# A change to a kernel

A Trainium2 kernel in raw Bass. Each change is traced through the code before it is run; then its result is given, and at the end why.

## The inputs

From the reference program:

~~~python
kernel_name = 'mk_prb_d1_jaxref_r8_c0c512'
~~~

The reference program's inputs, by name, type and shape:

~~~text
L0_attn_hidden_states: float32 [2, 512, 512]
L0_attn_qkv_w: float32 [12288, 512]
L0_attn_out_w: float32 [512, 4096]
L0_attn_gate_w: float32 [4096, 512]
L0_attn_norm_w: float32 [4096]
L0_ffn_W_base: float32 [512, 512]
L0_ffn_b_base: float32 [512]
L0_ffn_W_router: float32 [8, 512]
L0_ffn_A: float32 [8, 16, 512]
L0_ffn_B: float32 [8, 512, 16]
~~~

## The kernel

This version passes the check below. Parts that the changes do not touch are left out, as marked.

~~~python
from contextlib import ExitStack
import concourse.bass as bass
from concourse import mybir
F32 = mybir.dt.float32
F32R = mybir.dt.float32r
ALU = mybir.AluOpType
ACT = mybir.ActivationFunctionType
AX = mybir.AxisListType
P = 128
BATCH, SEQ, HID = 2, 512, 512
HEADS, D = 32, 128
KC = HID // P
TB = SEQ // P
NTB = BATCH * TB
GH = 2
GROUPS = HEADS // GH
# ... lines 17 to 21 left out
SGS = HEADS // 4
STEPS = 8
UNITS = 8
V1, V2, QK1, QK2, G23, QK3, QK0, G01 = range(UNITS)
# ... lines 26 to 44 left out
SLOPES = tuple(2.0 ** (-8.0 / HEADS * (h + 1)) * (1.0 - 1 / (32 - 1 + 1e-5) + 1e-5) for h in range(HEADS))
# ... lines 46 to 61 left out
def build(nc, x, w_chunks, norm_w, a_router, b_base, slopes, out):
    x_tok = x.rearrange("b (t p) c -> p (b t) c", p=P)
    out_tok = out.rearrange("b (t p) c -> p (b t) c", p=P)
    near_dram = nc.dram_tensor("near_dram", (HEADS, P, 2 * P), F32, kind="Internal").ap()
    hw_dram = nc.dram_tensor("hw_dram", (P, NTB * P), F32, kind="Internal").ap()
    ctx = ExitStack()
    with ctx:
        def sb(name, shape, dt=F32, at=ctx):
            return at.enter_context(nc.sbuf_tensor(name, shape, dt))
# ... lines 71 to 77 left out
        with ExitStack() as early:
            near = [sb(f"near{i}", [P, HEADS // 2, 2 * P], at=early) for i in range(2)]
        c_hi = sb("c_hi", [P, 4, 2, SEQ], F32R)
        c_lo = sb("c_lo", [P, 4, 2, SEQ], F32R)
        acc = sb("acc", [P, NTB, HID])
# ... lines 83 to 94 left out
        slope = sb("slope", [P, HEADS])
        far = sb("far", [P, 2, HEADS])
        norm = sb("norm", [P, HEADS])
        half_norm = sb("half_norm", [P, HEADS])
        norm_now = sb("norm_now", [P, 4])
        minus_half = sb("minus_half", [P, 6 * NTB])
        rs = sb("rs", [P, 4, NTB])
        q_hi, q_lo, k_hi, k_lo, q_last, k_last, y = ([None] * BATCH for _ in range(7))
# ... lines 103 to 111 left out
        with ExitStack() as before:
            x_t = sb("x_t", [P, KC, BATCH, SEQ], at=before)
            diff = sb("diff", [P, 2 * P], at=before)
            ar = sb("ar", [P, KC, ER + EXPERTS], at=before)
# ... lines 116 to 120 left out
            h_keep = sb("h_keep", [P, NTB, ER + EXPERTS], at=before)
            rank, hot1, hot2, sm = (sb(f"sm{i}", [P, NTB, EXPERTS], at=before) for i in range(4))
            top1, top2, pick, gap = (sb(f"sm1_{i}", [P, NTB], at=before) for i in range(4))
            stats = sb("stats", [P, NTB, 6], at=before)
            mean_var = sb("mean_var", [P, NTB, 2], at=before)
        with ExitStack() as within:
            v_hi, v_lo, v_last = ({} for _ in range(3))
# ... lines 128 to 139 left out
        with ExitStack() as after:
            hw_hi = sb("hw_hi", [P, NTB * P], F32R, after)
            hw_lo = sb("hw_lo", [P, NTB * P], F32R, after)
# ... lines 143 to 145 left out
        t_raw = acc[:, :, :].rearrange("p (k c) n -> p k c n", c=2)
        hw_t = acc[:, 0:2, :].rearrange("p a n -> p (a n)")
# ... lines 148 to 157 left out
        turn = [score[:, 0, :], score[:, 1, :], att, outp]
# ... lines 159 to 161 left out
        x_in = [sem(f"x_in{t}") for t in range(NTB)]
# ... lines 163 to 168 left out
        consts, diff_made, near_made, ln = sem("consts"), sem("diff_made"), sem("near_made"), sem("ln")
        pow_ready, pow_done, xn_ready, turned = sem("pow_ready"), sem("pow_done"), sem("xn_ready"), sem("turned")
        xh_done, xl_done, xt_done = sem("xh_done"), sem("xl_done"), sem("xt_done")
        first_whi, first_qlo, first_wlo, first_ready = sem("first_whi"), sem("first_qlo"), sem("first_wlo"), sem("first_ready")
# ... lines 173 to 177 left out
        combos, wohi, wolo = sem("combos"), sem("wohi"), sem("wolo")
        whi = {j: sem(f"whi{j}") for j in range(1, 5)}
        wlo = {j: sem(f"wlo{j}") for j in range(1, 5)}
        m_done = {m: sem(f"m{m}_done") for m in range(1, 8)}
        m1_copied, u2_made, u2_copied, u3_copied = sem("m1_copied"), sem("u2_made"), sem("u2_copied"), sem("u3_copied")
        c22_made, c12_made = sem("c22_made"), sem("c12_made")
        silued = {c: sem(f"silued_{c}") for c in "pqrx"}
        high = {c: sem(f"high_{c}") for c in "pqrx"}
        free = {c: sem(f"free_{c}") for c in "pqrx"}
        tab_made = sem("tab_made")
        s01, s23, mask01, mask23 = sem("s01"), sem("s23"), sem("mask01"), sem("mask23")
        phi01_done, phi2_done, plo01_done, plo2_done = sem("phi01_done"), sem("phi2_done"), sem("plo01_done"), sem("plo2_done")
        att_ready, squared, summed, gated_done = sem("att_ready"), sem("squared"), sem("summed"), sem("gated_done")
        ghi_done, glo_done, out_ready, acc_done = sem("ghi_done"), sem("glo_done"), sem("out_ready"), sem("acc_done")
        hwhi_done, hwlo_done, bthi_done, btlo_done = sem("hwhi_done"), sem("hwlo_done"), sem("bthi_done"), sem("btlo_done")
        rms_ready, result_done, scaled = sem("rms_ready"), sem("result_done"), sem("scaled")
        e_ready, e_added, part_done = sem("e_ready"), sem("e_added"), sem("part_done")
        root_done = [sem(f"root_done{b}") for b in range(BATCH)]
        last_out, last_done = sem("last_out"), sem("last_done")
        block = ctx.enter_context(nc.Block())
        def piece(w, j):
            return {1: w[:, 0, :], 2: w[:, 3:6, :], 3: w[:, 1:3, :], 4: w[:, 6, :]}[j]
        def piece_source(i, j):
            r = raw[RAW_OF[i] % 2]
            return {1: r[:, 0, :], 2: combo[:, 0:3, :], 3: r[:, 1:4:2, :], 4: combo[:, 3, :]}[j]
        def v_part(tile, i):
            return tile[:, 0:2, :].rearrange("p t n -> p (t n)") if i == V1 else tile[:, 2, :]
        @block.sync
        def _(sp):
            def load_rows(slot, first, second):
                for r, q in enumerate((first, second)):
                    sp.dma_start(raw[slot][:, 2 * r:2 * r + 2, :], w_chunks[bass.ds(q, 1)].rearrange("a p (c n) -> (a p) c n", c=2)).then_inc(raw_in[slot], 16)
            def load_v(slot, half, first, second, step):
                for r, (q, by) in enumerate(((first, step), (second, 3))):
                    sp.dma_start(raw[slot][:, 2 * r:2 * r + 2, :], w_chunks[bass.ds(q, 2, by)][:, :, half * 256:half * 256 + 256].rearrange("a p n -> p a n")).then_inc(raw_in[slot], 16)
            def load_base(slot, first, second):
                for c, q in enumerate((first, second)):
                    sp.dma_start(raw[slot][:, c:4:2, :], w_chunks[bass.ds(q, 1)].rearrange("a p (r n) -> (a p) r n", r=2)).then_inc(raw_in[slot], 16)
            def load_near(head):
                at_least(sp, mask01, 4 * head)
                at_least(sp, mask23, 4 * head)
# ... lines 219 to 227 stand in the diff
            load_rows(1, 4, 7)
            sp.dma_start(ar[:], a_router).then_inc(ar_in, 16)
            sp.dma_start(slope[:], slopes.rearrange("(a h) -> a h", a=1).to_broadcast([P, HEADS])).then_inc(slope_in, 16)
            sp.dma_start(norm[:], norm_w).then_inc(norm_in, 16)
            sp.wait_ge(first_qlo, 1)
# ... lines 233 to 242 stand in the diff
                unit_taken(g, V1)
                load_rows(0, 20 * g + 5, 20 * g + 6)
                unit_taken(g, V2)
                load_rows(1, 20 * g + 10, 20 * g + 12)
                load_near(4 * g + 1)
                unit_taken(g, QK1)
                load_rows(0, 20 * g + 8, 20 * g + 9)
                unit_taken(g, QK2)
                load_rows(1, 20 * g + 13, 20 * g + 17)
                if first:
                    sp.wait_ge(hwt_done, 2)
                    sp.dma_start(hw_dram, hw_t).then_inc(hw_out, 16)
                sp.wait_ge(wolo, 2 * g + 1)
                load_rows(0, 20 * g + 15, 20 * g + 16)
                unit_taken(g, G23)
                if final:
                    load_base(1, FFN_W[0], FFN_W[2])
                else:
                    load_rows(1, 20 * g + 20, 20 * g + 22)
                load_near(4 * g + 2)
                unit_taken(g, QK3)
                if final:
                    sp.wait_ge(hw_out, 16)
                    sp.dma_start(raw[0][:, :, :].rearrange("p a n -> p (a n)"), hw_dram).then_inc(raw_in[0], 16)
                    sp.wait_ge(hwlo_done, 1)
                    sp.dma_start(raw[0][:, 0:2, :], w_chunks[FFN_B:FFN_B + 1].rearrange("a p (c n) -> (a p) c n", c=2)).then_inc(raw_in[0], 16)
                    sp.wait_ge(btlo_done, 1)
                load_rows(0, 20 * g + 18, 20 * g + 19)
                unit_taken(g, QK0)
                if final:
                    load_base(1, FFN_W[1], FFN_W[3])
                else:
                    load_rows(1, 20 * g + 23, 20 * g + 27)
                load_near(4 * g + 3)
                if not final:
                    sp.wait_ge(wolo, 2 * g + 2)
                    load_v(0, 0, 20 * g + 21, 20 * g + 31, 3)
                    unit_taken(g, G01)
                    load_v(1, 1, 20 * g + 21, 20 * g + 31, 3)
                    load_near(4 * g + 4)
# ... lines 283 to 288 left out
            for b in range(BATCH):
                sp.wait_ge(s23, 2 * STEPS * SGS - 2 + 2 * b)
                for t in range(TB):
                    sp.dma_start(y[b][:, t, :], x_tok[:, b * TB + t, :]).then_inc(y_in[b][t // 2], 16)
            for t in (0, 1, 2, 3, 4, 5, 6, 7):
# ... lines 294 to 300 left out
                if t < NTB - 1:
                    sp.dma_start(out_tok[:, t, :], acc[:, t, :]).then_inc(stored, 16)
            for i in range(2):
                cols = slice(256 * i, 256 * i + 256)
                sp.wait_ge(last_done, TB + i)
                sp.dma_start(out_tok[:, NTB - 1, cols], acc[:, NTB - 1, cols]).then_inc(stored, 16)
            sp.wait_ge(stored, 16 * (NTB + 1))
        @block.gpsimd
        def _(pool):
# ... lines 310 to 325 left out
            def weights(g):
                def combine(i):
                    n = unit(g, i)
                    r = raw[RAW_OF[i] % 2]
                    pool.wait_ge(raw_in[RAW_OF[i] % 2], weights_in(g, i))
                    for j in (2, 4):
                        at_least(pool, whi[j], n)
                        at_least(pool, wlo[j], n)
                    pool.tensor_tensor(combo[:, 0, :], r[:, 2, :], r[:, 3, :], ALU.add).then_inc(combos, 1)
                    pool.tensor_tensor(combo[:, 2, :], r[:, 0, :], r[:, 2, :], ALU.subtract).then_inc(combos, 1)
                    pool.wait_ge(combos, 4 * n + 1)
                    pool.tensor_tensor(combo[:, 1, :], combo[:, 0, :], r[:, 0, :], ALU.subtract).then_inc(combos, 1)
                    pool.wait_ge(combos, 4 * n + 3)
                    pool.tensor_tensor(combo[:, 3, :], r[:, 1, :], combo[:, 1, :], ALU.subtract).then_inc(combos, 1)
                def low(i, j):
                    n = unit(g, i)
                    pool.wait_ge(whi[j], n + 1)
                    pool.tensor_tensor(piece(w_lo[i % 2], j), piece_source(i, j), piece(w_hi[i % 2], j).bitcast(F32),
                                       ALU.subtract).then_inc(wlo[j], 1)
                return combine, low
            def body(g, first=False, final=False):
                combine, low = weights(g)
# ... lines 348 to 368 left out
                def part_result(t):
# ... lines 370 to 376 left out
                    pool.tensor_tensor(acc[:, TB + t, :], acc[:, TB + t, :], y[1][:, t, :], ALU.add).then_inc(part_done, 1)
# ... lines 378 to 384 left out
                if final:
                    low(V2, 3)
                    low(V2, 4)
                    combine(QK1)
# ... lines 389 to 394 left out
                    combine(QK2)
# ... lines 396 to 400 left out
                    combine(G23)
# ... lines 402 to 406 left out
                    combine(QK3)
# ... lines 408 to 412 left out
                    combine(QK0)
# ... lines 414 to 419 left out
                    combine(G01)
# ... lines 421 to 442 left out
                combine(QK1)
# ... lines 444 to 449 left out
                combine(QK2)
# ... lines 451 to 455 left out
                combine(G23)
                low(G23, 3)
                out_low(0)
                low(G23, 2)
                low(G23, 4)
                add_square(2)
                combine(QK3)
                low(QK3, 1)
                low(QK3, 3)
                low(QK3, 2)
                low(QK3, 4)
                low(QK0, 1)
                add_square(3)
                combine(QK0)
                low(QK0, 2)
                low(QK0, 4)
                low(QK0, 3)
                combine(G01)
                low(G01, 1)
                low(G01, 2)
                add_square(4)
                low(G01, 4)
                add_square(5)
                low(G01, 3)
                out_low(1)
                add_square(6)
                combine(NEXT + V1)
                low(NEXT + V1, 1)
                low(NEXT + V1, 3)
                low(NEXT + V1, 2)
                low(NEXT + V1, 4)
                low(NEXT + V2, 1)
                combine(NEXT + V2)
                add_square(7)
                low(NEXT + V2, 2)
            combine, low = weights(0)
            power(1, slice(0, 2))
            power(2, slice(2, TB))
            pool.wait_ge(first_qlo, 1)
            pool.wait_ge(first_whi, 2)
            pool.tensor_tensor(first_lo[:, 0, 2:4], raw[0][:, 2:4, :], first_hi[:, 0, 2:4].bitcast(F32), ALU.subtract).then_inc(first_wlo, 1)
# ... lines 497 to 512 stand in the diff
                body(g)
# ... lines 514 to 522 stand in the diff
            def units(g):
                def copy_m1(i):
                    n = unit(g, i)
                    act.wait_ge(m_done[1], n + 1)
                    at_least(act, free["x"], n)
                    copy(xs[:], bp).then_inc(m1_copied, 1)
                def copy_u2(i):
                    n = unit(g, i)
                    act.wait_ge(u2_made, n + 1)
                    at_least(act, c12_made, n)
                    copy(ys[:], bq).then_inc(u2_copied, 1)
                def copy_u3(i):
                    n = unit(g, i)
                    act.wait_ge(m_done[7], n + 1)
                    copy(xs[:], bq).then_inc(u3_copied, 1)
                def made(i, c):
                    n = unit(g, i)
                    if c in "pq":
                        act.wait_ge(m_done[2 if c == "p" else 4], n + 1)
                    else:
                        act.wait_ge(c22_made if c == "x" else c12_made, n + 1)
                def silu(i, c):
                    cols = slice(0, SEQ if i == V1 or (i != V2 and ROW[c] == 0) else 256 if i == V2 else K_COLS)
                    made(i, c)
                    act.activation(banks[c][:, cols], banks[c][:, cols], ACT.Silu).then_inc(silued[c], 1)
                def scored(i, b):
                    s = 2 * (HEAD_OF[i] - 1) + b
                    at_least(act, s23, 2 * (STEPS * g + s) + 2)
                def whole(i, c):
                    b = COL[c]
                    if i == V2:
                        made(i, c)
                        at_least(act, att_ready, STEPS * (g - 1) + 4 * ROW[c] + 2 + b + 1)
                        act.activation(v_last[ROW[c], b][:], banks[c][:, 256:512], ACT.Silu)
                    elif ROW[c] == 1:
                        made(i, c)
                        scored(i, b)
                        act.activation(k_last[b][:], banks[c][:, K_COLS:], ACT.Silu)
                    else:
                        act.wait_ge(silued[c], ev(g, i) + 1)
                        scored(i, b)
# ... lines 564 to 578 left out
                def weight(i, j):
                    n = unit(g, i)
                    if j in (1, 3):
                        act.wait_ge(raw_in[RAW_OF[i] % 2], weights_in(g, i))
                    else:
                        act.wait_ge(combos, 4 * n + (3 if j == 2 else 4))
                    used = n if i == QK1 else n - 1
                    for m in {1: (1,), 2: (5, 7), 3: (2, 4), 4: (3,)}[j]:
                        at_least(act, m_done[m], used)
                    copy(piece(w_hi[i % 2], j), piece_source(i, j)).then_inc(whi[j], 1)
                return copy_m1, copy_u2, copy_u3, silu, whole, hi, gate, weight
            def body(g, first=False, final=False):
# ... lines 591 to 616 left out
                def scale_part(t):
                    act.wait_ge(root_done[1], 1)
                    act.wait_ge(acc_done, 16 * g + TB + t + 1)
                    copy(acc[:, TB + t, :], acc[:, TB + t, :], scale=rs[:, 1, TB + t:TB + t + 1]).then_inc(scaled, 1)
# ... lines 621 to 942 left out
                silu(QK0, "q")
                gated_hi(6)
                whole(QK0, "q")
                hi(QK0, "q")
                whole(QK0, "x")
                weight(NEXT + V1, 1)
                probs01(7)
                hi(QK0, "x")
                probs2(7)
                weight(NEXT + V1, 3)
                silu(QK0, "r")
                weight(NEXT + V1, 2)
                whole(QK0, "r")
                weight(NEXT + V1, 4)
                hi(QK0, "r")
                copy_m1(G01)
                weight(NEXT + V2, 1)
                squares(7)
                copy_u2(G01)
                copy_u3(G01)
                weight(NEXT + V2, 2)
                gate(G01, "x")
                gated_hi(7)
                gate(G01, "q")
                gate(G01, "p")
                weight(NEXT + V2, 3)
            copy_m1, copy_u2, copy_u3, silu, whole, hi, gate, weight = units(0)
            act.wait_ge(diff_made, 2)
            def nears(heads):
                for h in heads:
                    act.activation(near[h // 16][:, h % 16, :], diff[:], ACT.Exp, scale=SLOPES[h]).then_inc(near_made, 1)
            def turned_in(t):
                return turn[t % 4].rearrange("p (c n) -> p c n", c=KC)
            def tokens_hi(t):
                tok = slice(t % TB * P, t % TB * P + P)
                act.wait_ge(turned, t + 1)
                if t < TB:
                    copy(b_hi[:, 0:2, :, tok].rearrange("p a c n -> p (a c) n"), turned_in(t)).then_inc(xh_done, 1)
                else:
                    copy(b12_hi[:, :, tok], turned_in(t)[:, 0:2, :])
# ... lines 983 to 992 stand in the diff
            def first_k(b):
# ... lines 994 to 999 stand in the diff
                act.wait_ge(first_ready, TB * b + 3 + h)
                act.activation(tanh_g[:, 2 * h + b, :], first_bank[2 + h], ACT.Tanh, scale=0.5).then_inc(first_gate, 1)
            def combo_hi(k, made):
                act.wait_ge(made, 1)
                copy(c_hi[:, k], t_raw[:, k]).then_inc(t_hi_done, 1)
            def keep_h(k):
# ... lines 1006 to 1061 stand in the diff
            body(SGS - 1, final=True)
        @block.vector
        def _(dve):
            done = [0]
            def link(ins):
                done[0] += 1
                ins.then_inc(ln, 1)
                dve.wait_ge(ln, done[0])
            def refine(k, cols, last=None):
                v, y_, a, b = (rs[:, i, cols] for i in range(4))
                dve.wait_ge(pow_done, k)
                link(dve.tensor_tensor(a, y_, y_, ALU.mult))
                link(dve.scalar_tensor_tensor(out=b, in0=a, scalar=-0.5, in1=v, op0=ALU.mult, op1=ALU.mult))
                root = dve.scalar_tensor_tensor(out=y_, in0=b, scalar=1.5, in1=y_, op0=ALU.add, op1=ALU.mult)
                if last is None:
                    link(root)
                else:
                    root.then_inc(last, 1)
            def units(g):
                def make_u2(i):
                    n = unit(g, i)
                    dve.wait_ge(m_done[6], n + 1)
                    dve.wait_ge(m1_copied, n + 1)
                    dve.tensor_tensor(bq, bq, xs[:], ALU.add).then_inc(u2_made, 1)
                def make_c22(i):
                    n = unit(g, i)
                    dve.wait_ge(m_done[5], n + 1)
                    dve.wait_ge(u3_copied, n + 1)
                    dve.tensor_tensor(xs[:], br, xs[:], ALU.add).then_inc(c22_made, 1)
                def make_c12(i):
                    n = unit(g, i)
                    dve.wait_ge(m_done[3], n + 1)
                    dve.wait_ge(u2_copied, n + 1)
                    dve.tensor_tensor(br, br, ys[:], ALU.add).then_inc(c12_made, 1)
                def lo(i, c):
                    dve.wait_ge(high[c], ev(g, i) + 1)
                    if i in (V1, V2):
                        part, of = v_part(v_lo[ROW[c], COL[c]], i), v_part(v_hi[ROW[c], COL[c]], i)
                    else:
                        part, of = ((q_lo, q_hi) if ROW[c] == 0 else (k_lo, k_hi))
                        part, of = part[COL[c]][:], of[COL[c]][:]
                    dve.tensor_tensor(part, banks[c][:, 0:part.shape[-1]], of.bitcast(F32), ALU.subtract).then_inc(free[c], 1)
                return make_u2, make_c22, make_c12, lo
            def make_far(H):
                dve.wait_ge(near_in, 16 * H + 16)
                for i in range(2):
                    dve.tensor_scalar(table[:, (2 + i) * P:(3 + i) * P], table[:, P:2 * P],
                                      far[:, i, bass.ds(H, 1)], None, ALU.mult).then_inc(tab_made, 1)
            def body(g, first=False, final=False):
# ... lines 1111 to 1123 left out
                def far_of(h):
                    make_far(4 * g + h)
# ... lines 1126 to 1164 left out
                def experts(a):
                    return a[:].unsqueeze(2).to_broadcast([P, NTB, EXPERTS])
# ... lines 1167 to 1195 left out
                def add_out(t):
# ... lines 1197 to 1201 left out
                    tile = acc[:, TB * (t // TB % 2) + t % TB, :]
                    if first and t == 0:
                        dve.wait_ge(hw_out, 16)
                    if first and t < NTB:
# ... lines 1206 to 1208 left out
                def add_base(i, c):
# ... lines 1210 to 1217 left out
                    else:
                        dve.wait_ge(part_done if b else result_done, TB)
                        to = acc[:, TB * b + 2:TB * b + TB]
# ... lines 1221 to 1232 left out
                def mean_square(b, n):
                    cols = slice(TB * b, TB * b + TB)
                    dve.wait_ge(rms_ready, n + 1)
                    dve.tensor_scalar(rs[:, 0, cols], score23[:, cols], 1.0 / (HEADS * D), EPS, ALU.mult, ALU.add).then_inc(pow_ready, 1)
                def inverse_root(b, n):
                    refine(4 + n, slice(TB * b, TB * b + TB), root_done[b])
                def combined(t, of, more, cols=slice(0, HID)):
                    return dve.scalar_tensor_tensor(out=acc[:, t, cols], in0=of, scalar=rs[:, 1, t:t + 1], in1=more, op0=ALU.mult, op1=ALU.add)
                def result(t):
                    dve.wait_ge(root_done[0], 1)
                    dve.wait_ge(acc_done, 16 * g + NTB + t + 1)
# ... lines 1244 to 1247 left out
                    combined(t, acc[:, t, :], y[0][:, t, :]).then_inc(result_done, 1)
                def last_result(t):
# ... lines 1250 to 1253 left out
                    for i, cols in enumerate((slice(0, 256), slice(256, HID)) if t == TB - 1 else (slice(0, HID),)):
                        dve.wait_ge(last_out, t + i + 1)
                        combined(TB + t, (bq if cols.start else last_bank[t])[:, cols], acc[:, TB + t, cols], cols).then_inc(last_done, 1)
# ... lines 1257 to 1500 left out
                probs_lo01(5)
                gated_lo(4)
                probs_lo2(5)
                far_of(3)
                lo(QK3, "q")
                add_out(6)
                lo(QK3, "r")
                mask(6, 0)
                mask(6, 1)
                gate_att(5)
                mask(6, 2)
                make_u2(QK0)
                mask(6, 3)
                probs_lo01(6)
                add_out(7)
                gated_lo(5)
                probs_lo2(6)
                make_c22(QK0)
                lo(QK0, "p")
                gate_att(6)
                mask(7, 0)
                gated_lo(6)
                mask(7, 1)
                lo(QK0, "q")
                mask(7, 2)
                mask(7, 3)
                make_c12(QK0)
                add_out(8)
                probs_lo01(7)
                probs_lo2(7)
                lo(QK0, "x")
                far_of(4)
                add_out(9)
                lo(QK0, "r")
                make_u2(G01)
                gate_att(7)
                add_out(10)
                make_c22(G01)
                add_out(11)
                gated_lo(7)
            for e in range(EXPERTS):
# ... lines 1542 to 1548 stand in the diff
            def variance(n):
                dve.wait_ge(ln, done[0])
                for t in part[n]:
                    dve.bn_aggr(mean_var[:, t, :], stats[:, t, :]).then_inc(ln, 1)
                done[0] += len(part[n])
                dve.wait_ge(ln, done[0])
                ts = slice(part[n][0], part[n][-1] + 1)
                dve.tensor_scalar(rs[:, 0, ts], mean_var[:, ts, 1], EPS, None, ALU.add).then_inc(pow_ready, 1)
                dve.wait_ge(pow_ready, n + 1)
            def normalise(n):
                refine(n + 1, slice(part[n][0], part[n][-1] + 1))
                for t in part[n]:
                    dve.tensor_scalar(acc[:, t, :], acc[:, t, :], mean_var[:, t, 0:1], rs[:, 1, t:t + 1],
                                      ALU.subtract, ALU.mult).then_inc(xn_ready, 1)
            def tokens_lo(t):
                tok = slice(t % TB * P, t % TB * P + P)
                in_ = turn[t % 4].rearrange("p (c n) -> p c n", c=KC)
                dve.wait_ge(xh_done, t + 1)
                if t < TB:
                    dve.tensor_tensor(b_lo[:, 0:2, :, tok].rearrange("p a c n -> p (a c) n"), in_,
                                      b_hi[:, 0:2, :, tok].rearrange("p a c n -> p (a c) n").bitcast(F32), ALU.subtract).then_inc(xl_done, 1)
# ... lines 1570 to 1578 stand in the diff
                dve.wait_ge(t_hi_done, n)
                dve.tensor_tensor(c_lo[:, k], t_raw[:, k], c_hi[:, k].bitcast(F32), ALU.subtract).then_inc(t_lo_done, 1)
            for n in range(2):
                for t in part[n]:
                    measure(t)
                variance(n)
            normalise(0)
            normalise(1)
            dve.wait_ge(first_whi, 1)
            dve.tensor_tensor(first_lo[:, 0, 0:2], raw[0][:, 0:2, :], first_hi[:, 0, 0:2].bitcast(F32), ALU.subtract).then_inc(first_qlo, 1)
            for t in range(TB):
                tokens_lo(t)
            for t in range(TB, NTB):
                measure(t)
# ... lines 1593 to 1616 stand in the diff
            body(SGS - 1, final=True)
        @block.tensor
        def _(pe):
            def three(out_, a_hi, a_lo, b_hi, b_lo, start, stop):
                pe.matmul(out_, a_hi, b_hi, start=start, stop=False, skip_group_check=True)
                pe.matmul(out_, a_hi, b_lo, start=False, stop=False, skip_group_check=True)
                return pe.matmul(out_, a_lo, b_hi, start=False, stop=stop, skip_group_check=True)
            def expert(to, t, half, start):
                tok, cols = slice(t * P, t * P + P), slice(256 * half, 256 * half + 256)
                return three(to, hw_hi[:, tok], hw_lo[:, tok], bt_hi[:, cols], bt_lo[:, cols], start, False)
            def product(g, i, m, by_token=False, base=False):
                n = unit(g, i)
                b = BANK_OF[m]
                hi, lo = tokens(m)
                if m in (1, 5, 6):
                    at_least(pe, free[b], n)
                else:
                    pe.wait_ge({7: u2_copied, 2: m1_copied, 4: u3_copied, 3: c22_made}[m], n + 1)
                pair = i % 2 if by_token else 0
                pe.wait_ge(wlo[PIECE_OF[m]], n + (2 if by_token and pair == 0 else 1))
                wi = PRODUCT[m][0]
                fresh = m in (1, 5, 6)
                if base and m in (2, 3, 4):
                    pe.wait_ge(hwlo_done, 1)
                    pe.wait_ge(btlo_done, 1)
                    for t in range(2):
                        expert(banks[b][:, t * 256:t * 256 + 256], TB * COL[b] + 2 * pair + t, ROW[b], False)
                if by_token:
                    for t in range(2):
                        tok = slice((2 * pair + t) * P, (2 * pair + t + 1) * P)
                        for kc in range(2):
                            mm = three(banks[b][:, t * 256:t * 256 + 256], hi[:, kc, tok], lo[:, kc, tok],
                                       w_hi[kc][:, wi, :], w_lo[kc][:, wi, :], fresh and t == 0 and kc == 0, kc == 1)
                else:
                    for kc in range(2):
                        w = slice(kc * P, kc * P + P)
                        mm = three(banks[b], w_hi[i % 2][:, wi, w], w_lo[i % 2][:, wi, w], hi[:, kc, :], lo[:, kc, :],
                                   fresh and kc == 0, kc == 1)
                mm.then_inc(m_done[m], 1)
            def body(g, first=False, final=False):
                def prod(i, *ms):
# ... lines 1658 to 1706 left out
                def output(*ts):
                    for t in ts:
# ... lines 1709 to 1714 left out
                        pair, b = t // NTB % 2, t // TB % 2
# ... lines 1716 to 1885 left out
            def turn_tokens(t):
                pe.wait_ge(xn_ready, t + 1)
                if t >= TB:
                    pe.wait_ge(xt_done, t - TB + 1)
                for c in range(KC):
                    mm = pe.transpose(turn[t % 4][:, c * P:(c + 1) * P], acc[:, t, c * P:(c + 1) * P], ident[:])
                mm.then_inc(turned, 1)
            def router(t):
                pe.wait_ge(xt_done, max(t, TB + t // 3) + 1)
                at = t % 3 * (ER + EXPERTS)
                for kc in range(KC):
                    mm = pe.matmul(routed[t // 3][:, at:at + ER + EXPERTS], x_t[:, kc, t // TB, t % TB * P:t % TB * P + P], ar[:, kc, :],
                                   start=t % 3 == 0 and kc == 0, stop=kc == KC - 1, skip_group_check=True)
                mm.then_inc(h_ready, 1)
            def first_rows(r, b):
                pe.wait_ge(first_wlo, r // 2 + 1)
                pe.wait_ge(xl_done, TB * b + TB)
                if b == 1:
                    pe.wait_ge(first_low if r < 2 else first_gate, r % 2 + 1)
                for kc in range(KC):
                    w = slice(kc % 2 * P, kc % 2 * P + P)
                    at = 2 * (r % 2) + kc // 2
                    if b == 0:
                        hi, lo = b_hi[:, kc // 2, kc % 2, :], b_lo[:, kc // 2, kc % 2, :]
                    elif kc < 2:
                        hi, lo = b12_hi[:, kc, :], b12_lo[:, kc, :]
                    else:
                        hi, lo = b_hi[:, 2, kc % 2, :], b_lo[:, 2, kc % 2, :]
                    mm = three(first_bank[r], first_hi[:, r // 2, at, w], first_lo[:, r // 2, at, w], hi, lo, kc == 0, kc == KC - 1)
                mm.then_inc(first_ready, 1)
            def first_head():
                def q(half, w_, b_, first, last):
                    tok = slice(256 * half, 256 * half + 256)
                    for kc in range(KC):
                        w = slice(kc % 2 * P, kc % 2 * P + P)
                        mm = pe.matmul(bp[:, tok], w_[:, 0, kc // 2, w], b_[:, kc // 2, kc % 2, tok], start=first and half == 0 and kc == 0,
                                       stop=last and kc == KC - 1, skip_group_check=True)
                    return mm
                def k(w_, b_, first, last):
                    for kc in range(KC):
                        w = slice(kc % 2 * P, kc % 2 * P + P)
                        mm = pe.matmul(bq, w_[:, 0, 2 + kc // 2, w], b_[:, kc // 2, kc % 2, :], start=first and kc == 0,
                                       stop=last and kc == KC - 1, skip_group_check=True)
                    return mm
                pe.wait_ge(first_whi, 2)
                for half in range(2):
                    pe.wait_ge(xh_done, 2 * half + 2)
                    q(half, first_hi, b_hi, True, False)
                k(first_hi, b_hi, True, False)
                pe.wait_ge(first_qlo, 1)
                for half in range(2):
                    q(half, first_lo, b_hi, False, False)
                for half in range(2):
                    pe.wait_ge(xl_done, 2 * half + 2)
                    mm = q(half, first_hi, b_lo, False, half == 1)
                mm.then_inc(first_ready, 1)
                k(first_hi, b_lo, False, False)
# ... lines 1943 to 1949 stand in the diff
                turn_tokens(t)
            first_head()
            first_rows(2, 0)
            for t in range(TB, NTB):
                turn_tokens(t)
            first_rows(3, 0)
            pe.wait_ge(ar_in, 16)
            for t in range(4):
                router(t)
            first_rows(0, 1)
            first_rows(1, 1)
            for t in range(4, NTB):
                router(t)
            first_rows(2, 1)
            first_rows(3, 1)
            pe.wait_ge(t_lo_done, 2)
            pe.wait_ge(first_low, TB)
            body(0, first=True)
            with pe.Fori(1, SGS - 1) as g:
                body(g)
            body(SGS - 1, final=True)
def kernel(L0_attn_hidden_states, L0_attn_qkv_w, L0_attn_out_w, L0_attn_gate_w, L0_attn_norm_w,
           L0_ffn_W_base, L0_ffn_b_base, L0_ffn_W_router, L0_ffn_A, L0_ffn_B):
    import numpy as np
    import concourse.bacc as bacc
    from concourse import mybir as mb
    from concourse.bass_utils import run_bass_kernel_spmd
    def rows(w):
        return np.asarray(w).T.reshape(KC, P, -1).transpose(1, 0, 2)
    qkv = np.asarray(L0_attn_qkv_w).reshape(HEADS, 3, D, KC, P)
    gate = np.asarray(L0_attn_gate_w).reshape(HEADS, 1, D, KC, P)
    qkg = np.concatenate([qkv[:, 0:2], gate], axis=1).transpose(0, 4, 1, 3, 2).reshape(HEADS, P, 3, KC * P)
    v = qkv[:, 2].reshape(GROUPS, GH, D, KC, P).transpose(0, 4, 3, 1, 2).reshape(GROUPS, P, 2, 512)
    o = np.asarray(L0_attn_out_w).T.reshape(HEADS, D, HID)
    base = rows(L0_ffn_W_base)
    b_t = np.asarray(L0_ffn_B).transpose(0, 2, 1).reshape(ER, HID)
    chunks = [qkg[0, :, 0], v[0, :, 0], v[0, :, 1], qkg[0, :, 1], qkg[0, :, 2]]
    for g in range(GROUPS):
        h = GH * g
        chunks += [qkg[h + 1, :, 0], qkg[h + 1, :, 1], qkg[h + 1, :, 2], o[h], o[h + 1]]
# ... lines 1990 to 1994 left out
    ins = {
        "x": np.asarray(L0_attn_hidden_states), "w_chunks": np.stack(chunks),
        "norm_w": np.asarray(L0_attn_norm_w).reshape(HEADS, D).T, "a_router": a_r,
# ... lines 1998 to 2006 left out
~~~

## The check

Each version is built for the chip and then run in the instruction-level simulator with its race detector on. The run must end, and the outputs must be finite and agree with the reference within bounds. A version can fail by a data race, a semaphore race, a deadlock, NaN or inf, wrong values, a read of memory that it has not written, or a refusal by the build. The simulator fills memory that was never written with NaN and refuses most reads of bytes that still belong to an earlier tile. The race detector takes semaphore waits and drains, with what follows from them, as order. Queue order serves between TensorE's matmuls and transposes, except in the row-tile case below; on another engine it does not order a compute instruction's write after an earlier compute instruction's read, whatever the distance. It also counts as data races, when nothing orders them, two engines on one PSUM bank and 32-partition quadrant, reads included; two matmuls from different row tiles of one tiling mode into one bank and quadrant; and two Pool instructions in which different Q7 cores both read or both write the same 16 partitions, the cores being counted from each operand's start partition. A wait on an engine's compute instruction covers its earlier compute instructions. Most reads of SBUF or PSUM bytes last written under another tensor's name are refused, padding included.

## Change 1, to the kernel above

~~~diff
--- before.py
+++ after.py
@@ -219,9 +219,8 @@
                 sp.dma_start(table[:, 0:2 * P], near_dram[bass.ds(head, 1)].rearrange("a p n -> (a p) n")).then_inc(near_in, 16)
             def unit_taken(g, i):
                 sp.wait_ge(wlo[3], unit(g, i) + 1)
-            for t in range(2):
-                sp.dma_start(acc[0:P // 2, t, :], x_tok[0:P // 2, t, :]).then_inc(x_in[t], 16)
-            sp.dma_start(acc[:, 2, :], x_tok[:, 2, :]).then_inc(x_in[2], 16)
+            for t in (0, 2):
+                sp.dma_start(acc[:, t, :], x_tok[:, t, :]).then_inc(x_in[t], 16)
             load_rows(0, 0, 3)
             for t in range(TB, NTB):
                 sp.dma_start(acc[:, t, :], x_tok[:, t, :]).then_inc(x_in[t], 16)
@@ -233,10 +232,11 @@
             sp.wait_ge(first_wlo, 1)
             load_v(0, 0, 1, 11, 1)
             for i in range(2):
+                if i == 1:
+                    sp.wait_ge(first_wlo, 2)
+                    load_v(1, 1, 1, 11, 1)
                 sp.wait_ge(near_made, HEADS // 2 * (i + 1))
                 sp.dma_start(near_dram[HEADS // 2 * i:HEADS // 2 * (i + 1)].rearrange("h p n -> p h n"), near[i][:]).then_inc(near_out, 16)
-            sp.wait_ge(first_wlo, 2)
-            load_v(1, 1, 1, 11, 1)
             sp.wait_ge(near_out, 32)
             load_near(0)
             def body(g, first=False, final=False):
@@ -497,16 +497,16 @@
             pool.wait_ge(first_whi, 3)
             pool.tensor_tensor(first_lo[:, 1], raw[1][:], first_hi[:, 1].bitcast(F32), ALU.subtract).then_inc(first_wlo, 1)
             power(3, slice(TB, NTB))
-            pool.wait_ge(xn_ready, NTB)
+            pool.wait_ge(xn_ready, TB + 1)
+            low(V1, 3)
             combine(V1)
+            low(V1, 4)
+            low(V1, 2)
+            combine(V2)
+            low(V2, 2)
             pool.wait_ge(xt_done, NTB)
             pool.tensor_tensor(t_raw[:, 2], x_t[:, 2:4, 1, :], x_t[:, 0:2, 1, :], ALU.subtract).then_inc(t3_made, 1)
-            low(V1, 2)
-            low(V1, 4)
             low(V1, 1)
-            low(V1, 3)
-            combine(V2)
-            low(V2, 2)
             low(V2, 1)
             body(0, first=True)
             with pool.Fori(1, SGS - 1) as g:
@@ -514,9 +514,8 @@
             body(SGS - 1, final=True)
         @block.scalar
         def _(act):
-            for t in range(2):
-                act.dma_start(acc[P // 2:P, t, :], x_tok[P // 2:P, t, :]).then_inc(x_in[t], 16)
-            act.dma_start(acc[:, 3, :], x_tok[:, 3, :]).then_inc(x_in[3], 16)
+            for t in (1, 3):
+                act.dma_start(acc[:, t, :], x_tok[:, t, :]).then_inc(x_in[t], 16)
             act.preload_act_table_set("exp_and_others")
             def copy(out_, in_, **kw):
                 return act.activation(out_, in_, ACT.Copy, **kw)
@@ -983,10 +982,13 @@
                     copy(b_hi[:, 2, :, tok], turned_in(t)[:, 2:4, :]).then_inc(xh_done, 1)
             def tokens_whole(t):
                 act.wait_ge(xl_done, t + 1)
+                if t == 1:
+                    act.wait_ge(xt_done, 1)
                 copy(x_t[:, :, t // TB, t % TB * P:t % TB * P + P], turned_in(t)).then_inc(xt_done, 1)
             def first_q(b):
                 act.wait_ge(first_ready, TB * b + 1)
                 act.activation(bp, bp, ACT.Silu).then_inc(first_silu, 1)
+            def split_q(b):
                 act.wait_ge(first_silu, 2 * b + 1)
                 copy(q_last[b][:], bp[:, K_COLS:])
                 copy(q_hi[b][:], bp).then_inc(first_high, 1)
@@ -994,6 +996,7 @@
                 act.wait_ge(first_ready, TB * b + 2)
                 act.activation(bq[:, 0:K_COLS], bq[:, 0:K_COLS], ACT.Silu).then_inc(first_silu, 1)
                 act.activation(k_last[b][:], bq[:, K_COLS:], ACT.Silu)
+            def split_k(b):
                 act.wait_ge(first_silu, 2 * b + 2)
                 copy(k_hi[b][:], bq[:, 0:K_COLS]).then_inc(first_high, 1)
             def first_gates(b, h):
@@ -1006,56 +1009,61 @@
                 n = 3 if k < 2 else 2
                 act.wait_ge(h_ready, 3 * k + n)
                 copy(h_keep[:, 3 * k:3 * k + n, :].rearrange("p t n -> p (t n)"), routed[k][:, 0:n * (ER + EXPERTS)]).then_inc(h_kept, 1)
-            nears(range(15))
+            nears(range(17))
             act.wait_ge(raw_in[0], 32)
             for r in range(2):
                 copy(first_hi[:, 0, 2 * r:2 * r + 2], raw[0][:, 2 * r:2 * r + 2, :]).then_inc(first_whi, 1)
             tokens_hi(0)
-            nears((15,))
             tokens_hi(1)
-            nears((16,))
+            nears((17,))
             tokens_hi(2)
             tokens_hi(3)
+            nears((18,))
             act.wait_ge(raw_in[1], 32)
             copy(first_hi[:, 1], raw[1][:]).then_inc(first_whi, 1)
-            nears(range(17, HEADS))
+            nears(range(19, HEADS))
             act.wait_ge(slope_in, 16)
             for i in range(2):
                 act.activation(far[:, i, :], slope[:], ACT.Exp, scale=-float(P * (i + 1))).then_inc(near_made, 1)
+            tokens_whole(1)
+            tokens_whole(2)
+            tokens_whole(3)
+            weight(V1, 3)
             act.preload_act_table_set("silu_and_others")
-            for t in range(TB):
-                tokens_whole(t)
             tokens_hi(4)
+            first_q(0)
             tokens_hi(5)
             tokens_whole(4)
             tokens_hi(6)
+            tokens_hi(7)
+            split_q(0)
+            weight(V1, 4)
+            weight(V1, 2)
             tokens_whole(5)
-            tokens_hi(7)
             tokens_whole(6)
             tokens_whole(7)
-            first_q(0)
             first_k(0)
-            weight(V1, 2)
-            weight(V1, 4)
+            split_k(0)
+            first_gates(0, 0)
             weight(V1, 1)
-            weight(V1, 3)
-            first_gates(0, 0)
             first_gates(0, 1)
+            keep_h(0)
             act.wait_ge(near_out, 32)
             combo_hi(0, t1_made)
+            first_q(1)
+            weight(V2, 2)
+            split_q(1)
+            weight(V2, 1)
             combo_hi(1, t2_made)
+            first_k(1)
+            split_k(1)
+            keep_h(1)
             combo_hi(2, t3_made)
-            first_q(1)
             combo_hi(3, t4_made)
-            first_k(1)
-            keep_h(0)
-            keep_h(1)
             keep_h(2)
             first_gates(1, 0)
+            weight(V2, 3)
             first_gates(1, 1)
-            weight(V2, 2)
-            weight(V2, 1)
-            weight(V2, 3)
             body(0, first=True)
             with act.Fori(1, SGS - 1) as g:
                 body(g)
@@ -1542,7 +1550,7 @@
                 dve.memset(rank[:, :, e:e + 1], float(EXPERTS - e)).then_inc(ln, 1)
             done[0] += EXPERTS
             def measure(t):
-                dve.wait_ge(x_in[t], 32 if t < 2 else 16)
+                dve.wait_ge(x_in[t], 16)
                 dve.bn_stats(stats[:, t, :], acc[:, t, :]).then_inc(ln, 1)
                 done[0] += 1
             part = (range(2), range(2, TB), range(TB, NTB))
@@ -1570,9 +1578,10 @@
                 else:
                     dve.tensor_tensor(b12_lo[:, :, tok], in_[:, 0:2, :], b12_hi[:, :, tok].bitcast(F32), ALU.subtract)
                     dve.tensor_tensor(b_lo[:, 2, :, tok], in_[:, 2:4, :], b_hi[:, 2, :, tok].bitcast(F32), ALU.subtract).then_inc(xl_done, 1)
-            def first_lows(b):
+            def first_q_lo(b):
                 dve.wait_ge(first_high, 2 * b + 1)
                 dve.tensor_tensor(q_lo[b][:], bp, q_hi[b][:].bitcast(F32), ALU.subtract).then_inc(first_low, 1)
+            def first_k_lo(b):
                 dve.wait_ge(first_high, 2 * b + 2)
                 dve.tensor_tensor(k_lo[b][:], bq[:, 0:K_COLS], k_hi[b][:].bitcast(F32), ALU.subtract).then_inc(first_low, 1)
             def combo_lo(k, n):
@@ -1593,24 +1602,29 @@
             variance(2)
             dve.wait_ge(norm_in, 16)
             link(dve.tensor_scalar(half_norm[:], norm[:], 0.5, None, ALU.mult))
+            dve.tensor_copy(x_t[:, :, 0, 0:P], turn[0].rearrange("p (c n) -> p c n", c=KC)).then_inc(xt_done, 1)
             normalise(2)
-            for t in range(TB, NTB):
-                tokens_lo(t)
+            tokens_lo(4)
+            tokens_lo(5)
+            tokens_lo(6)
+            first_q_lo(0)
+            tokens_lo(7)
             dve.wait_ge(xt_done, NTB)
             dve.tensor_tensor(t_raw[:, 0], x_t[:, 0:2, 1, :], x_t[:, 0:2, 0, :], ALU.subtract).then_inc(t1_made, 1)
-            first_lows(0)
+            first_k_lo(0)
             dve.wait_ge(t1_made, 1)
             dve.tensor_tensor(t_raw[:, 1], x_t[:, 2:4, 1, :], t_raw[:, 0], ALU.subtract).then_inc(t2_made, 1)
+            dve.wait_ge(near_made, HEADS + 2)
+            make_far(0)
             dve.wait_ge(t2_made, 1)
             dve.tensor_tensor(t_raw[:, 3], x_t[:, 2:4, 0, :], t_raw[:, 1], ALU.subtract).then_inc(t4_made, 1)
+            first_q_lo(1)
             combo_lo(0, 1)
             combo_lo(1, 2)
-            first_lows(1)
+            first_k_lo(1)
             combo_lo(2, 3)
             dve.wait_ge(t4_made, 1)
             combo_lo(3, 4)
-            dve.wait_ge(near_made, HEADS + 2)
-            make_far(0)
             body(0, first=True)
             with dve.Fori(1, SGS - 1) as g:
                 body(g)
@@ -1943,7 +1957,7 @@
                 pe.wait_ge(first_wlo, 1)
                 k(first_lo, b_hi, False, True).then_inc(first_ready, 1)
             pe.wait_ge(consts, 2)
-            for _ in range(16):
+            for _ in range(20):
                 pe.matmul(outp[:, 0:P], ident[:], ident[:], start=True, stop=True, skip_group_check=True)
             pe.wait_ge(consts, CONSTS)
             for t in range(TB):
~~~

### Trace

1. Hunks in order.
- SP loads: tiles 0 and 2 go whole into `acc`, 16 each on `x_in[t]`.
- SP: `load_v(1, ...)` moves ahead of the second `near_dram` store, keeping `first_wlo>=2`.
- Pool: `xn_ready` wait becomes 5; order is now low(V1,3), combine(V1), low(V1,4), low(V1,2), combine(V2), low(V2,2), t3, low(V1,1), low(V2,1).
- ACT loads: tiles 1 and 3 whole.
- `tokens_whole`: for t=1 adds `xt_done>=1`.
- `first_q` and `first_k` split off `split_q` and `split_k`.
- ACT prologue reordered; `tokens_whole(0)` removed.
- DVE `measure` waits 16; `first_lows` split; new copy of `turn[0]` into `x_t` with `xt_done`; `make_far(0)` earlier.
- PE: 20 warm-up matmuls into `outp[:, 0:P]`.

2. Loads. Each `x_in[t]` now gets one DMA of 16 and `measure` waits 16, so the counts agree. The warm-ups are TensorE only, and queue order places them before the transposes into `outp`.

3. New DVE copy. It is an fp32 read of PSUM and a write to SBUF, legal on VectorE. `tokens_lo(0)` waited `xh_done>=1`, which followed `turned>=1`, so the source is written. Does ACT touch that bank at once? `turn[1]` is `score[:, 1, :]`, 512 fp32 further, the next bank. ACT's next read of `turn[0]` is `tokens_hi(4)`, behind `turned>=5`, and `turn_tokens(4)` waits `xt_done>=1`. Can another increment meet that wait? ACT's first increment follows `act.wait_ge(xt_done, 1)`, so value 1 is DVE's alone. Values 2..8 are tiles 1..7 in ACT order, so `turn_tokens(t)` waiting t-3 covers tile t-4, and `router(7)` waiting max(7,6)+1=8 covers tile 7. ACT wrote the `x_t` bytes at a comparable point before.

4. Can DVE reach the copy? It needs `variance(2)`, `norm_in` and `xh_done` up to 4. ACT issues `tokens_hi(0..3)` before `tokens_whole(1)`. SP issues the norm DMA before `first_qlo`. No cycle forms here.

5. `near` counts. nears(0..16), 17, 18, 19..31 give 32 increments in head order, then 2 for `far`. SP's 16 and 32 still cover each half, and `make_far(0)` keeps `HEADS + 2`. SP's `load_v(1)` needs `first_wlo>=2`, from Pool after `first_whi>=3`, which ACT posts after `raw_in[1]>=32`; `load_rows(1, 4, 7)` is earlier on SP. `make_far(0)` waits `near_in>=16`, reached through `near_out>=32` with no `mask01` or `mask23` wait at n=0.

6. Pool against ACT, n=0 for V1 and n=1 for V2 (the value of `unit` is left out; this reading matches `4 * n + 3`). `weight(V1,3)` needs `raw_in[0]`, from `load_v(0)` after `first_wlo>=1`, and no `m_done` (used=-1). Pool: `power(3)` needs DVE `variance(2)`; `xn_ready>=5` needs `normalise(2)`, which needs `pow_done>=3`. low(V1,3) then meets `whi[3]>=1`. combine(V1) raises `combos` to 4; ACT's `weight(V1,4)` waits 4 and `weight(V1,2)` waits 3. combine(V2) waits `whi[2], wlo[2], whi[4], wlo[4] >= 1`, all posted earlier, so `combo` is not overwritten under a reader. low(V2,2) waits `whi[2]>=2`, from ACT's `weight(V2,2)`. Pool's t3 comes only after that.

7. Does ACT reach `weight(V2,2)` without t3? Before it: `keep_h(0)` needs `h_ready>=3`; PE's `router(0..2)` needs `xt_done>=5`, posted by `tokens_whole(4)`. `combo_hi(0)` needs `t1_made`; DVE posts it after `first_q_lo(0)`, `tokens_lo(7)` and `xt_done>=8`. `first_q(1)` needs `first_ready>=5` from `first_rows(0,1)`, which waits `xl_done>=8` and `first_low>=1`, both available. `weight(V2,2)` waits `combos>=7`, met by combine(V2). `combo_hi(2, t3_made)` comes later, so that path is open. `weight(V2,1)` waits on nothing from Pool. `keep_h(1)` needs `router(5)`, after `first_rows(1,1)`, which waits `first_low>=2` from `first_k_lo(0)`, after `split_k(0)`. All are reachable.

8. ACT middle stretch. `tokens_hi(4)` needs `turned>=5`; PE first runs `first_head` and `first_rows(2,0)` (`first_wlo>=2`, `xl_done>=4`), available. `tokens_hi(7)` needs `turned>=8`, with `xt_done>=4` (tile 3) and `xn_ready>=8`. `tokens_whole(4)` needs `tokens_lo(4)`. `tokens_lo(7)` follows `first_q_lo(0)`, which needs `split_q(0)`, issued after `tokens_hi(7)` and before `tokens_whole(7)`. No deadlock appears.

9. `first_silu` and `first_high` order: q0, k0, q1, k1 give 1, 2, 3, 4 on both, matching `2b+1` and `2b+2`. `first_low` keeps the order q0, k0, q1, k1. On `bp`, DVE's read follows the `q_hi` copy, whose wait covers the `q_last` copy. PE's rewrite of `bp` waits `first_low>=1`.

10. Writes into `acc` through `t_raw`. With `acc` as `(k c)`, `t_raw[:, 2]` is tiles 4 and 5, read by PE transposes; `xt_done>=8` follows `turned>=8`, so Pool's write is covered. DVE's t1 keeps the same wait.

11. Writes that moved earlier. `weight(V1,3)` now writes `w_hi[0][:, 1:3]` right after `tokens_whole(3)`, and low(V1,3) writes `w_lo[0]` after `xn_ready>=5`. Before, both followed `first_q(0)` and `first_k(0)`, that is `first_ready>=2`. If `w_hi`/`w_lo` share bytes with `first_hi`/`first_lo`, PE reads of those in `first_head` are unordered against the write. However, `first_rows(r,1)` reads every part of `first_hi` even after the old `weight(V1,*)` position, so V1's tiles cannot overlap it. For V2 the old writes followed `first_gates(1,1)`; now `weight(V2,2)`, `weight(V2,1)` follow only `first_ready>=5`, and `weight(V2,3)` only 7. PE's `first_rows(1..3,1)` still reads `first_hi`/`first_lo` then. Whether `w_hi[1]`/`w_lo[1]` overlap them depends on allocations that are left out. The three different positions of the V2 weights fit a piecewise overlap or none, and cannot be tested.

12. Earlier `q_hi[0]`, `q_last[0]` and `combo` writes. `split_q(0)` now precedes `tokens_whole(5..7)`, and the first `combo` write follows `xn_ready>=5` where it followed 8. The old wait of 8 suggests that `combo` may share bytes with something DVE reads in `normalise(2)`, such as `mean_var` or `refine` scratch. `stats` was last read in `variance(2)`, covered by 5. `mean_var[:, 5..7]` is read after increment 5, but combine(V1) writes `combo` only after low(V1,3). The placement of `combo` is left out.

13. `make_far(0)` writes `table[:, 2P:4P]` earlier, after `near_in>=16`, and reads `far` after 34. The placement of `table` is left out; the DMA into its first half sits at nearly the same point as before.

14. Weighing. The printed lines show matching counts, no cycle of waits and no unordered access. The riskiest new access is DVE's read of `turn[0]` sharing `xt_done` with ACT, closed by `act.wait_ge(xt_done, 1)` in `tokens_whole(1)`. The remaining exposure is a possible overlap under the earlier V2 weight and `combo` writes, which would show as a data race but rests on unseen allocations. The forecast is a pass.

Verdict before the run: it passes the check (chance of passing: 62 in 100).

### Result

The version failed with a data race.

~~~text
RaceCondition: Single-core race (core 0)
WRITE(raw0) without proper synchronization with prior op READ(raw0) which is Activation instruction #69, but this WRITE is only synchronized with Activation instructions through #47. The current op is SDMA packets on HWDGE queue of SP (qSPDynamicHW) engines 0,1,2,3,4,5,6,7,8,9,10,11,12,13,14,15 (#20 on engine 0).
Prior Instruction I-1236 : ACT Activation wait:S[raw_in0]>=64 out=[dt.float32r@w_hi0_set:[[1792, 128], [1, 256]]] in=[dt.float32@raw0_set:[[1024, 128], [1, 256]], 0, 1, 0] func=ActivationFunctionType.Copy  update:S[whi1]++1
Current Instruction I-79 :  SP DMACopy wait:S[wlo3]>=1 out=[dt.float32@raw0_set:[[1024, 128], [1, 512]]] in=[dt.float32@w_chunks_set+327680:[[512, 128], [1, 512]]] queue=qSPDynamicHW mode=Copy oob_is_err=True cce_op=AluOpType.bypass single_packet=False ant_dge_precooked=True  update:S[raw_in0]+=16
~~~

## Trying a fix

SP's write I-79 waits only for `wlo3` >= 1. Its source offset 327680 is chunk 5, so it is `load_rows(0, 20 * g + 5, 20 * g + 6)` behind `unit_taken(g, V1)` at g = 0. The prior read I-1236 takes `raw0` and updates `whi1`: it is `weight(V1, 1)`, ACT instruction 69, while the wait reaches ACT only through 47. The change put `low(V1, 3)` first on Pool, before `combine(V1)` and `low(V1, 1)`, which also read `raw[0]`; formerly it came last of V1. A repair must order the reload after `low(V1, 1)`, now V1's last reader. That waits for `weight(V1, 1)` and follows Pool's other reads, so `wlo[1]` serves and the new order stays. The printed later units take `low` 1 before `low` 3 wherever both show; pieces 2 and 4 read `combo`.

~~~diff
--- before.py
+++ after.py
@@ -242,4 +242,6 @@
             def body(g, first=False, final=False):
                 unit_taken(g, V1)
+                if first:
+                    sp.wait_ge(wlo[1], 1)
                 load_rows(0, 20 * g + 5, 20 * g + 6)
                 unit_taken(g, V2)
~~~

The first `wlo[1]` increment is from `low(V1, 1)`, ordered after every V1 read of `raw[0]` on ACT and Pool. The later increment from `low(V2, 1)` follows it on Pool. No cycle shows: V2's chunks are already requested, and t3 needs no later SP load. The risk is a hidden second fault, likely an overlap under the earlier `combo` or V2 weight writes, whose allocations are left out. A pass remains more likely. Chance of passing: 70 in 100.

The patched version passed the check.

The run confirms the missing order before the reload and the wait that supplies it; the patched version was not run on a chip. This cures the fault: `low(V1, 1)` is itself the last V1 read of `raw[0]`. The Pool and ACT orders of the change are kept. Given up is overlap: the reload of chunks 5 and 6 also stands behind `low(V2, 2)` and the t3 subtraction. No other printed place shows the slip.

## Why change 1 failed

The rule comes from the code: `sp.wait_ge(wlo[3], unit(g, i) + 1)` is enough by itself to release a slot only if the increment of `low(i, 3)` is ordered after every read of the slot on both engines. Before the change, `combine(V1)` and `low(V1, 1)`, which waits on `whi[1]`, stood ahead of `low(V1, 3)` on Pool, so that one increment covered them all.

A chip could be harmed (not run): the Trainium skill, "Trainium Architecture — The Big Picture", states that engines synchronize only through semaphores, so chunk 5 can replace V1's weights before they are read.

The trace in hindsight. Step 6 wrote "low(V1,3) then meets `whi[3]>=1`" and treated the Pool reorder only as a question of deadlock and of `combo` reuse. It followed what `low(V1, 3)` waits on, never who waits on its increment. No step visited `unit_taken` or its use in SP's `body`, though both are printed.

Step 11 examined the writes of the moved `weight` calls and did not ask whether their source stayed intact. Step 14's "no unordered access" is false, and so is its claim that the remaining exposure lay in overlaps under unseen allocations: the race was in printed lines.

The overlaps suspected in steps 11 and 12 were not faults for the check: the patched version keeps `weight(V2, 1)`, `weight(V2, 2)`, `weight(V2, 3)` and the `xn_ready` wait of 5 where the change put them, and it passed.

To carry over. When a change reorders the readers of a reused buffer, find every wait on the semaphores they increment. Where one increment releases the buffer to the next DMA, check that each read on each engine is still ordered before that increment, or that another wait before the DMA covers it, as `wlo[1]` does in the patch.
